# Redistribution of the closing FFN stage: high/low split of the hidden pieces, output-product schedule and final residual sums across VectorE, ScalarE, GpSimd and TensorE

A Trainium2 kernel in raw Bass, reviewed for correctness before it was run.

## The reference

~~~python
import numpy as np
import jax
import jax.numpy as jnp
def _softmax(x, axis=-1):
    return jax.nn.softmax(x, axis=axis)
def _gelu(x):
    return jax.nn.gelu(x, approximate=True)
def _silu(x):
    return jax.nn.silu(x)
def _sigmoid(x):
    return jax.nn.sigmoid(x)
def _layernorm(x, axis=-1, eps=1e-05):
    m = jnp.mean(x, axis=axis, keepdims=True)
    v = jnp.var(x, axis=axis, keepdims=True)
    return (x - m) / jnp.sqrt(v + eps)
def _scatter_add(tgt, idx, src, axis=0):
    return tgt.at[idx].add(src)
def _segment_sum(src, seg, n):
    return jax.ops.segment_sum(src, seg, n)
kernel_name = 'mk_xattn_ffn_d1_seqx_r4_3e3110'
def setup_inputs(seed: int=0):
    np.random.seed(seed)
    _w = jnp.asarray
    def _rec_inputs():
        import jax
        import jax.numpy as jnp
        _rk = jax.random.key(seed)
        x = 7.22e-05 + 1 * jax.random.normal(jax.random.fold_in(_rk, 1), (1, 2048, 256), jnp.float32)
        _lenS = 2048 - jax.random.randint(jax.random.fold_in(_rk, 7), (1,), 0, max(1, 2048 // 4) + 1, jnp.int32)
        _lenS2 = 1601 - jax.random.randint(jax.random.fold_in(_rk, 8), (1,), 0, max(1, 1601 // 4) + 1, jnp.int32)
        _ctx_1024P = jax.random.normal(jax.random.fold_in(_rk, 11), (1, 16, 256), jnp.float32)
        _ctx_1024c = jax.random.dirichlet(jax.random.fold_in(_rk, 511), 0.3 * jnp.ones((16,), jnp.float32), (1, 1601))
        _ctx_1024t = jnp.einsum('bsk,bkd->bsd', _ctx_1024c, _ctx_1024P)
        _ctx_1024t = _ctx_1024t * jax.lax.rsqrt(jnp.mean(jnp.square(_ctx_1024t)) + 1e-12) * 0.953939
        ctx_1024 = 4.13588e-05 + 0.999923 * (_ctx_1024t + 0.3 * jax.random.normal(jax.random.fold_in(_rk, 611), (1, 1601, 256), jnp.float32))
        return (x, ctx_1024)
    x, ctx_1024 = _rec_inputs()
    def _L0_xattn_setup():
        import math
        import jax, jax.numpy as jnp
        import numpy as np
        H = 16
        D_MODEL = 256
        DK = D_MODEL // H
        K_FACTOR = 2
        def _time_delay_agg_inference(v, corr):
            B, _, _, L = v.shape
            top_k = min(int(K_FACTOR * math.log(L)), L)
            mean_value = jnp.mean(corr, axis=(1, 2))
            weights, delay = jax.lax.top_k(mean_value, top_k)
            tmp_corr = jax.nn.softmax(weights, axis=-1)
            idx = (delay[:, :, None] + jnp.arange(L)) % L
            gathered = jnp.take_along_axis(v[:, None], idx[:, :, None, None, :], axis=-1)
            return jnp.einsum('bk,bkhdl->bhdl', tmp_corr, gathered)
        key = jax.random.key(seed)
        ks = jax.random.split(key, 11)
        B, L, D = (4, 512, D_MODEL)
        s = 1.0 / math.sqrt(D)
        return {'queries': jax.random.normal(ks[0], (B, L, D), jnp.float32), 'keys': jax.random.normal(ks[1], (B, L, D), jnp.float32), 'values': jax.random.normal(ks[2], (B, L, D), jnp.float32), 'Wq': jax.random.normal(ks[3], (D, H * DK), jnp.float32) * s, 'bq': jnp.zeros((H * DK,), jnp.float32), 'Wk': jax.random.normal(ks[4], (D, H * DK), jnp.float32) * s, 'bk': jnp.zeros((H * DK,), jnp.float32), 'Wv': jax.random.normal(ks[5], (D, H * DK), jnp.float32) * s, 'bv': jnp.zeros((H * DK,), jnp.float32), 'Wo': jax.random.normal(ks[6], (H * DK, D), jnp.float32) * s, 'bo': jnp.zeros((D,), jnp.float32)}
    _L0_xattn_all = _L0_xattn_setup()
    _L0_xattn_in = {k: v for k, v in _L0_xattn_all.items() if k in ('Wq', 'bq', 'Wk', 'bk', 'Wv', 'bv', 'Wo', 'bo')}
    del _L0_xattn_all
    def _L0_ffn_setup():
        import jax, jax.numpy as jnp
        import numpy as np
        def _ste(w, w_q):
            return w + jax.lax.stop_gradient(w_q - w)
        def quantize_w8_per(w, axis):
            amax = jnp.clip(jnp.max(jnp.abs(w), axis=axis, keepdims=True), 1e-08, None)
            scale = 127.0 / amax
            w_q = jnp.clip(jnp.round(w * scale), -128.0, 127.0) / scale
            return _ste(w, w_q)
        def quantize_a16(x):
            amax = jnp.clip(jnp.max(jnp.abs(x)), 1e-08, None)
            scale = 32767.0 / amax
            x_q = jnp.clip(jnp.round(x * scale), -32768.0, 32767.0) / scale
            return _ste(x, x_q)
        key = jax.random.key(seed)
        k1, k2, k3 = jax.random.split(key, 3)
        d_model, d_ff = (256, 1024)
        x = jax.random.normal(k1, (4, 512, d_model), dtype=jnp.float32)
        W_in = jax.random.normal(k2, (d_model, d_ff), dtype=jnp.float32) / np.sqrt(d_model)
        b_in = jnp.zeros((d_ff,), dtype=jnp.float32)
        W_out = jax.random.normal(k3, (d_ff, d_model), dtype=jnp.float32) / np.sqrt(d_ff)
        b_out = jnp.zeros((d_model,), dtype=jnp.float32)
        return {'x': x, 'W_in': W_in, 'b_in': b_in, 'W_out': W_out, 'b_out': b_out}
    _L0_ffn_all = _L0_ffn_setup()
    _L0_ffn_in = {k: v for k, v in _L0_ffn_all.items() if k in ('W_in', 'b_in', 'W_out', 'b_out')}
    del _L0_ffn_all
    return {'x': x, 'ctx_1024': ctx_1024, 'L0_xattn_Wq': _L0_xattn_in['Wq'], 'L0_xattn_bq': _L0_xattn_in['bq'], 'L0_xattn_Wk': _L0_xattn_in['Wk'], 'L0_xattn_bk': _L0_xattn_in['bk'], 'L0_xattn_Wv': _L0_xattn_in['Wv'], 'L0_xattn_bv': _L0_xattn_in['bv'], 'L0_xattn_Wo': _L0_xattn_in['Wo'], 'L0_xattn_bo': _L0_xattn_in['bo'], 'L0_ffn_W_in': _L0_ffn_in['W_in'], 'L0_ffn_b_in': _L0_ffn_in['b_in'], 'L0_ffn_W_out': _L0_ffn_in['W_out'], 'L0_ffn_b_out': _L0_ffn_in['b_out']}
def reference(x, ctx_1024, L0_xattn_Wq, L0_xattn_bq, L0_xattn_Wk, L0_xattn_bk, L0_xattn_Wv, L0_xattn_bv, L0_xattn_Wo, L0_xattn_bo, L0_ffn_W_in, L0_ffn_b_in, L0_ffn_W_out, L0_ffn_b_out):
    import jax
    import jax.numpy as jnp
    def _L0_xattn_ref(queries, keys, values, Wq, bq, Wk, bk, Wv, bv, Wo, bo):
        import math
        import jax, jax.numpy as jnp
        import numpy as np
        H = 16
        D_MODEL = 256
        DK = D_MODEL // H
        K_FACTOR = 2
        def _time_delay_agg_inference(v, corr):
            B, _, _, L = v.shape
            top_k = min(int(K_FACTOR * math.log(L)), L)
            mean_value = jnp.mean(corr, axis=(1, 2))
            weights, delay = jax.lax.top_k(mean_value, top_k)
            tmp_corr = jax.nn.softmax(weights, axis=-1)
            idx = (delay[:, :, None] + jnp.arange(L)) % L
            gathered = jnp.take_along_axis(v[:, None], idx[:, :, None, None, :], axis=-1)
            return jnp.einsum('bk,bkhdl->bhdl', tmp_corr, gathered)
        B, Lq, _ = queries.shape
        Lk = keys.shape[1]
        q = (queries @ Wq + bq).reshape(B, Lq, H, DK)
        k = (keys @ Wk + bk).reshape(B, Lk, H, DK)
        v = (values @ Wv + bv).reshape(B, Lk, H, DK)
        if Lq > Lk:
            pad = ((0, 0), (0, Lq - Lk), (0, 0), (0, 0))
            k = jnp.pad(k, pad)
            v = jnp.pad(v, pad)
        else:
            k = k[:, :Lq]
            v = v[:, :Lq]
        qt = jnp.transpose(q, (0, 2, 3, 1))
        kt = jnp.transpose(k, (0, 2, 3, 1))
        vt = jnp.transpose(v, (0, 2, 3, 1))
        qf = jnp.fft.rfft(qt)
        kf = jnp.fft.rfft(kt)
        c = qf.real * kf.real + 1j * -(qf.imag * kf.imag)
        corr = jnp.fft.irfft(c, n=Lq).astype(qt.dtype)
        agg = _time_delay_agg_inference(vt, corr)
        out = jnp.transpose(agg, (0, 3, 1, 2)).reshape(B, Lq, H * DK)
        return out @ Wo + bo
    def _L0_ffn_ref(x, W_in, b_in, W_out, b_out):
        import jax, jax.numpy as jnp
        import numpy as np
        def _ste(w, w_q):
            return w + jax.lax.stop_gradient(w_q - w)
        def quantize_w8_per(w, axis):
            amax = jnp.clip(jnp.max(jnp.abs(w), axis=axis, keepdims=True), 1e-08, None)
            scale = 127.0 / amax
            w_q = jnp.clip(jnp.round(w * scale), -128.0, 127.0) / scale
            return _ste(w, w_q)
        def quantize_a16(x):
            amax = jnp.clip(jnp.max(jnp.abs(x)), 1e-08, None)
            scale = 32767.0 / amax
            x_q = jnp.clip(jnp.round(x * scale), -32768.0, 32767.0) / scale
            return _ste(x, x_q)
        W_in_sim = quantize_w8_per(W_in, axis=0)
        W_out_sim = quantize_w8_per(W_out, axis=1)
        x_sim = quantize_a16(x)
        hidden = jax.nn.gelu(x_sim @ W_in_sim + b_in, approximate=False)
        hidden_sim = quantize_a16(hidden)
        out = hidden_sim @ W_out_sim + b_out
        return out
    x = x + _L0_xattn_ref(_layernorm(x, axis=-1), ctx_1024, ctx_1024, L0_xattn_Wq, L0_xattn_bq, L0_xattn_Wk, L0_xattn_bk, L0_xattn_Wv, L0_xattn_bv, L0_xattn_Wo, L0_xattn_bo)
    x = x + _L0_ffn_ref(_layernorm(x, axis=-1), L0_ffn_W_in, L0_ffn_b_in, L0_ffn_W_out, L0_ffn_b_out)
    return x
_drawn_inputs = setup_inputs
def setup_inputs(seed=0):
    import zlib
    import numpy as np
    out = dict(_drawn_inputs(seed))
    spreads = {'L0_xattn_bq': (0.0, 0.1),
     'L0_xattn_bk': (0.0, 0.1),
     'L0_xattn_bv': (0.0, 0.1),
     'L0_xattn_bo': (0.0, 0.1),
     'L0_ffn_b_in': (0.0, 0.1),
     'L0_ffn_b_out': (0.0, 0.1)}
    factors = {}
    for name, (base, spread) in spreads.items():
        noise = np.random.default_rng([zlib.crc32(name.encode()), seed]).standard_normal(out[name].shape)
        drawn = base * np.exp(spread * noise) if base else spread * noise
        out[name] = jnp.asarray(drawn.astype(out[name].dtype))
    for name, factor in factors.items():
        out[name] = (out[name] * factor).astype(out[name].dtype)
    return out
~~~

## The kernel before

This version passed the check below.

Parts that the change does not touch are left out, as marked.

~~~python
import concourse.bass as bass
from concourse import mybir
from contextlib import ExitStack
import numpy as np
T = 2048
TC = 1601
D = 256
FF = 1024
NA, NB = 128, 16
NS, NG, NJ = 64, 16, 4
NM = 32
TOPK = int(2 * np.log(T))
AF = TC // NB
AP = 112
def shape_tables():
    a, b = np.arange(NA), np.arange(NB)
    F = np.zeros((NA, NS, 2))
    for s in range(NS):
        F[:, s, 0] = np.cos(2 * np.pi * ((s * a) % NA) / NA)
        F[:, s, 1] = -np.sin(2 * np.pi * ((s * a) % NA) / NA)
    F[:, 0, 1] = 1.0 - 2.0 * (a % 2)
    U = np.zeros((NS, NM, NB, 2))
    V = np.zeros((NS, NM, NB, 2))
# ... lines 24 to 44 left out
    P = V * (sign / D)[:, :, None, None]
    rows = [AF + 1 if x < TC - AF * NB else AF for x in range(NB)]
    ind = np.stack([F[0:rows[x]].sum(0) for x in range(NB)], 1)
    EK = np.zeros((2, NA, NS, 2))
# ... lines 49 to 55 left out
    out = {
        "F": F.reshape(NA, 128),
        "IN1": np.tile(ind[:, 1].reshape(1, 128), (128, 1)),
        "IN0": np.tile(ind[:, 0].reshape(1, 128), (128, 1)),
        "IND": ind.reshape(NG, 128).T,
        "BO": np.concatenate([np.tile([float(NA), 0.0], NB), np.zeros(96)])[:, None],
        "U": by_row(U), "P": by_row(P),
        "FR": np.tile(F.reshape(NA, NG, NJ, 2).transpose(2, 1, 3, 0).reshape(NS, 256), (2, 1)),
        "J": np.kron(np.eye(NJ), np.ones((NM, NG))),
        "JT": np.concatenate([np.kron(np.eye(NJ), np.ones((NG, NM))), np.zeros((64, 128))], 0),
        "G": np.tile(np.eye(NG), (2 * NJ, 1)),
# ... lines 67 to 82 left out
def build(nc, x, ctx_in, wqT, wkT, wvT, wo, winT, wout, cols, rows, tab, turn, out, at):
    f32, bf16, f16 = mybir.dt.float32, mybir.dt.bfloat16, mybir.dt.float16
    ALU, ACT, AX = mybir.AluOpType, mybir.ActivationFunctionType, mybir.AxisListType
    MAGIC = 12582912.0
    TAKEN = -3.3e38
    NCONST = tab.shape[1]
    es = ExitStack()
    with es:
        SL = 4096
        arena = es.enter_context(nc.sbuf_tensor("arena", [128, 9 * SL], f32))
# ... lines 93 to 98 left out
        BU = slot(4, 2048).rearrange("p (g c) -> p g c", g=NG)
        MIX = slot(4, 2048, 2048).rearrange("p (g c) -> p g c", g=NG)
# ... lines 101 to 104 left out
        H = arena[:, 1 * SL:5 * SL].rearrange("p (f t) -> p f t", f=8)
# ... lines 106 to 110 left out
        def sb(name, shape, dt=f32):
            return es.enter_context(nc.sbuf_tensor(name, shape, dt))
# ... lines 113 to 130 left out
        rowv = sb("rowv", [128, 2 * D])
        scr = sb("scr", [128, 4, 1024])
        scr16 = scr[:].rearrange("p n c -> p (n c)").bitcast(mybir.dt.int16)\
                      .rearrange("p (n c two) -> p n c two", n=4, two=2)[:, :, :, 0]
        winq_t = scr[:, 3, :].bitcast(bf16).rearrange("p (f d) -> p f d", f=8)
        gram = scr[:, 0, 0:512].rearrange("p (g c) -> p g c", g=NG)
        pr1 = scr[:, 0, 512:1024].rearrange("p (g c) -> p g c", g=NG)
        pr2 = scr[:, 1, 0:512].rearrange("p (g c) -> p g c", g=NG)
        own = scr[:, 1, 512:1024]
        ins = sb("ins", [128, NM])
        wide = sb("wide", [128, 2, 512])
# ... lines 142 to 156 left out
        v16, exv, eqv = small(16), small(16), small(16)
        cand = scr[0:NB, 2, 0:256]
        left = scr[0:NB, 2, 256:256 + 128]
        left2 = scr[:, 2, 512:512 + 256]
        r1, r2 = small(16), small(16)
        wx, wm, wom = small(8), small(8), small(8)
        rf, hrf, wg, rwg = small(8), small(8), small(1), small(1)
        ss1, ss2 = small(8), small(8)
        ym, hm, am, yb, hb = small(4), small(17), small(1), small(1), small(1)
        ysc, hsc, sc1, sc2 = small(1), small(1), small(8), small(1)
        a1, a2, a3 = small(1, 1), small(1, 1), small(1, 1)
        ones = sb("ones", [128, 128])
        inv = sb("inv", [1, 128])
        identb = sb("identb", [128, 128], bf16)
        ps = es.enter_context(nc.psum_tensor("ps", [128, 8, 512], f32))
        def sem(name):
            return es.enter_context(nc.semaphore(name))
        names = ("ld_F ld_in ld_turn ld_wqk ld_tab ld_wv ld_win ld_wout ld_col ld_row "
                 "pe dve_link act_link pool_const ind_ready ind0_ready x2b_ready nz_ready "
                 "xh_a xh_d qt_ready wqk_ready u_ready v_ready bq_ready z_ready cb_ready before_ready bias_ready vc_a vh_p rz_ready ss1_ready ss2_ready win_ready winr_ready woutr_ready woutq_ready wvo_ready bvo_ready bvb_ready gram_a gram_d ab_ready own_ready "
                 "mean_ready shift_ready wide_zero cand_ready v16_ready ex_ready eq_ready pre_ready wn_ready "
                 "vh_ready mix_a mix_d os_a os_d tr_a x2_ready sd_ready "
                 "var_ready rs_ready y_a y_d yt_ready am_ready a1_ready ysc_ready winq_ready "
                 "wom_ready wg_ready rf_ready yu_ready yhi_ready yq_ready h_ready hm_ready ha_ready hsc_ready "
                 "yq_scale hhi_first hu_a hu_d hu_p hhi_ready hq_ready o_ready out_done ct_ready ones_ready pool_chain iv_a x2_p y_p yhi_d xt_a xt_d identb_ready").split()
        S = {n: sem(n) for n in names}
        ld_ctx = [sem(f"ld_ctx{i}") for i in range(4)]
        ld_xs = [sem(f"ld_x{i}") for i in range(4)]
        order = []
        order += [("HT", 0)] + [("CD", i) for i in range(8)] + [("GG", 0), ("GG", 1), ("SU", 0)] + [("KP", i) for i in range(4)]
        order += [("XD", i) for i in range(4)] + [("KP", 4), ("KP", 5)] + [("XD", i) for i in range(4, 8)]
        order += [("WVO", 0), ("BVO", 0), ("GR", 0), ("GR", 1), ("KP", 6), ("KP", 7), ("UU", 0), ("GR", 2), ("SZ", 0), ("VP", 0)]
        order += [("UU", 1), ("IN", 0), ("VP", 1), ("IN", 1), ("VP", 2), ("TM", 0), ("VP", 3), ("VP", 4), ("BC", 0)]
        order += [("ME", 0), ("VP", 5), ("VP", 6), ("EQ", 0), ("VP", 7), ("VP", 8), ("EE", 0)] + [("VP", i) for i in range(9, 13)]
        order += [("OO", 0), ("VP", 13), ("OO", 1), ("VP", 14), ("OO", 2), ("VP", 15)] + [("OO", i) for i in range(3, 8)]
        order += [("WB", 0), ("TR", 0), ("WB", 1), ("TR", 1)]
        for i in range(6):
# ... lines 194 to 199 left out
        order += [("M1", i) for i in range(16, 32)] + [("HT", 7), ("HM1", 0), ("HM2", 0), ("HT", 8)]
        order += [("M2", i) for i in range(8)]
        nth = {u: n for n, u in enumerate(order)}
        emptied = {
            "HT": lambda i: [],
            "CD": lambda i: [(S["ct_ready"], i + 1)],
            "GG": lambda i: [(S["v_ready"], i + 1)],
            "SU": lambda i: [(S["u_ready"], 1)],
            "SZ": lambda i: [(S["cb_ready"], 1)],
            "XD": lambda i: [(S["xt_a" if i % 2 == 0 else "xt_d"], i // 2 + 1)],
            "KP": lambda i: [(S["qt_ready"], i + 1)],
            "GR": lambda i: [(S["gram_a"], i + 1), (S["gram_d"], i + 1)],
            "WVO": lambda i: [(S["wvo_ready"], 1)],
            "BVO": lambda i: [(S["bvo_ready"], 1)],
            "UU": lambda i: [(S["ab_ready"], i + 1)],
            "VP": lambda i: [(S["vc_a"], by_act(i))] if i in VP_ACT else [(S["vh_ready"], by_dve(i))],
            "IN": lambda i: [(S["own_ready"], i + 1)],
            "ME": lambda i: [(S["shift_ready"], 1)],
# ... lines 218 to 221 left out
            "TM": lambda i: [(S["mean_ready"], 1)],
            "BC": lambda i: [(S["v16_ready"], 1)],
            "EQ": lambda i: [(S["pre_ready"], 1)],
            "OO": lambda i: [(S["os_a" if i % 2 == 0 else "os_d"], i // 2 + 1)],
            "TR": lambda i: [(S["tr_a"], i + 1)],
            "IV": lambda i: [iv_emptied(i)],
            "TY": lambda i: [(S["yt_ready"], i + 1)],
            "AM1": lambda i: [(S["a1_ready"], 1)],
            "AM2": lambda i: [(S["ysc_ready"], 1)],
            "M1": lambda i: [(S["h_ready"], i + 1)],
            "HM1": lambda i: [(S["ha_ready"], 1)],
            "HM2": lambda i: [(S["hsc_ready"], 1)],
            "M2": lambda i: [(S["o_ready"], i + 1)],
        }
        POOL_SUMS = (4, 6)
        def added(i):
            by_pool = sum(k <= i for k in POOL_SUMS)
            return (S["x2_p"], by_pool) if i in POOL_SUMS else (S["x2_ready"], i + 1 - by_pool)
        def iv_emptied(i):
            return (S["iv_a"], sum(k <= i for k in POOL_SUMS)) if i in POOL_SUMS else added(i)
        Y_BLOCKS = {"y_a": (0, 1, 2, 3, 4, 8, 9, 10, 11, 12), "y_p": (5, 6, 7, 13, 14), "y_d": (15,)}
        def y_done(*blocks):
            counts = [(k, sum(b <= max(blocks) for b in own)) for k, own in Y_BLOCKS.items() if set(own) & set(blocks)]
            return [(S[k], n) for k, n in counts]
        VP_ACT = (1, 2, 3, 4, 5, 6, 7)
        def by_act(i):
            return sum(k <= i for k in VP_ACT)
        def by_dve(i):
            return i + 2 - by_act(i)
        HALVES = (slice(0, 12), slice(12, 16))
        GRAMS = (slice(0, 8), slice(8, 12), slice(12, 16))
        DVE_ROUNDS = (0, 1, 3, 7, 11)
        POOL_ROUNDS = (5, 9, 13)
        def piece(h, n):
            return h[:, n % 8, 1024 * (n // 8):1024 * (n // 8) + 1024]
        def rounded_by(n):
            by_dve, by_pool = sum(k <= n for k in DVE_ROUNDS), sum(k <= n for k in POOL_ROUNDS)
            if n in DVE_ROUNDS:
                return S["hu_d"], by_dve
            return (S["hu_p"], by_pool) if n in POOL_ROUNDS else (S["hu_a"], n + 1 - by_dve - by_pool)
        def bank(stage, i):
            return ps[:, nth[stage, i] % 8, :]
        def filled(eng, stage, i):
            eng.wait_ge(S["pe"], nth[stage, i] + 1)
        def take_bank(pe, stage, i):
# ... lines 267 to 274 left out
        def _(sp):
            n0, n1 = at["F"][1], at["IN0"][1]
            sp.dma_start(tabs[:, 0:n0], tab[:, 0:n0]).then_inc(S["ld_F"], 16)
            for i in range(4):
                sp.dma_start(cx[0:AP, 1024 * i:1024 * i + 1024], ctx_in[i]).then_inc(ld_ctx[i], 16)
            sp.dma_start(colv[:], cols).then_inc(S["ld_col"], 16)
            for w_s, w in ((wqT_s[:, :, 0:D], wqT), (wkT_s, wkT)):
                sp.dma_start(w_s, w.rearrange("(h p) n -> p h n", p=128)).then_inc(S["ld_wqk"], 16)
            for i in range(4):
                if i == 2:
                    sp.dma_start(tabs[:, n0:n1], tab[:, n0:n1]).then_inc(S["ld_in"], 16)
                sp.dma_start(xs[:, 1024 * i:1024 * i + 1024], x[i]).then_inc(ld_xs[i], 16)
            sp.dma_start(wvT_s, wvT.rearrange("(h p) n -> p h n", p=128)).then_inc(S["ld_wv"], 16)
            sp.dma_start(wo_s, wo.rearrange("(h p) n -> p h n", p=128)).then_inc(S["ld_wv"], 16)
            sp.dma_start(tabs[:, n1:NCONST], tab[:, n1:NCONST]).then_inc(S["ld_tab"], 16)
            sp.dma_start(wraw[:, 0:2048].rearrange("p (f d) -> p f d", f=8),
                         winT.rearrange("(f p) d -> p f d", p=128)).then_inc(S["ld_win"], 16)
            sp.dma_start(rowv[:], rows[0:1, :].to_broadcast([128, 2 * D])).then_inc(S["ld_row"], 16)
            sp.dma_start(BU.rearrange("p g c -> p (g c)"), turn).then_inc(S["ld_turn"], 16)
            sp.dma_start(wraw[:, 2048:4096].rearrange("p (f d) -> p f d", f=8),
                         wout.rearrange("(f p) d -> p f d", p=128)).then_inc(S["ld_wout"], 16)
            for i in range(8):
                sp.wait_ge(S["o_ready"], i + 1)
                sp.dma_start(out[i], xs[:, 512 * i:512 * i + 512]).then_inc(S["out_done"], 16)
            sp.wait_ge(S["out_done"], 8 * 16)
        def reciprocal_root(e, lo, hi, chain, first):
            r, n_, w = rs[:, lo:hi], nt[:, lo:hi], mv[:, lo:hi, 1]
            chain(first)
            chain(e.scalar_tensor_tensor(out=n_, in0=w, scalar=1e-5, in1=r, op0=ALU.add, op1=ALU.mult))
            chain(e.scalar_tensor_tensor(out=n_, in0=n_, scalar=-0.5, in1=r, op0=ALU.mult, op1=ALU.mult))
            chain(e.scalar_tensor_tensor(out=r, in0=n_, scalar=1.5, in1=r, op0=ALU.add, op1=ALU.mult))
            return e.scalar_tensor_tensor(out=nmr[:, lo:hi], in0=mv[:, lo:hi, 0], scalar=-1.0, in1=r,
                                          op0=ALU.mult, op1=ALU.mult)
        @block.gpsimd
        def _(pool):
            g = nc.gpsimd
            chained = [0]
            def chain(ins_):
                chained[0] += 1
                ins_.then_inc(S["pool_chain"], 1)
                pool.wait_ge(S["pool_chain"], chained[0])
            g.memset(ones[:], 1.0).then_inc(S["ones_ready"], 1)
            pool.wait_ge(S["ones_ready"], 1)
            g.memset(one, 1.0)
            g.memset(inv[:], 1.0 / 32767.0)
# ... lines 320 to 324 left out
            g.memset(MIX, 0.0).then_inc(S["nz_ready"], 1)
            pool.wait_ge(S["wide_zero"], 1)
            pool.wait_ge(S["nz_ready"], 1)
            pool.wait_ge(S["ld_in"], 16)
            i4 = indr[:].rearrange("p (s b r) -> p s b r", b=NB, r=2)
            g.tensor_copy(i4, tb("IN1").rearrange("p (s r) -> p s r", r=2).unsqueeze(2).to_broadcast([128, NS, NB, 2]))\
             .then_inc(S["ind0_ready"], 1)
            pool.wait_ge(S["ind0_ready"], 1)
            g.tensor_copy(i4[:, :, 0, :], tb("IN0").rearrange("p (s r) -> p s r", r=2)).then_inc(S["ind_ready"], 1)
            pool.wait_ge(S["ind_ready"], 1)
            pool.wait_ge(S["ld_tab"], 16)
            g.tensor_copy(identb[:], tb("I")).then_inc(S["identb_ready"], 1)
            g.tensor_copy(before[:, 0, :], tb("LS"))
            g.tensor_copy(before[:, 1, :], tb("L")).then_inc(S["before_ready"], 1)
            pool.wait_ge(S["identb_ready"], 1)
            pool.wait_ge(S["before_ready"], 1)
            pool.wait_ge(S["bvo_ready"], 1)
            for n, i in enumerate(VP_ACT):
                g.tensor_scalar(bias[:, 256 * n:256 * n + 256], bvo[:], tb("IND")[:, i:i + 1], None, ALU.mult).then_inc(S["bias_ready"], 1)
            pool.wait_ge(S["wn_ready"], 2)
            for n, i in enumerate(VP_ACT):
                pool.wait_ge(S["bias_ready"], n + 1)
                pool.wait_ge(S["vc_a"], n + 1)
                g.tensor_tensor(xh[:, 256 * i:256 * i + 256], xh[:, 256 * i:256 * i + 256], bias[:, 256 * n:256 * n + 256], ALU.add)\
                 .then_inc(S["vh_p"], 1)
            x3 = xs.rearrange("p (b d) -> p b d", b=NB)
            y3 = yn.rearrange("p (b d) -> p b d", b=NB)
            for n, i in enumerate(POOL_SUMS):
                pool.wait_ge(S["iv_a"], n + 1)
                g.tensor_tensor(xs[:, 512 * i:512 * i + 512], scr[:, n, 0:512], xs[:, 512 * i:512 * i + 512], ALU.add).then_inc(S["x2_p"], 1)
            for b in Y_BLOCKS["y_p"]:
                pool.wait_ge(S["rs_ready"], 3 + b // 8)
                g.tensor_scalar(y3[:, b, :], x3[:, b, :], mv[:, b, 0:1], rs[:, b:b + 1], ALU.subtract, ALU.mult).then_inc(S["y_p"], 1)
            pool.wait_ge(S["ld_row"], 16)
            pool.wait_ge(S["yq_ready"], 4)
            g.tensor_tensor(x3, x3, rowv[:, D:2 * D].unsqueeze(1).to_broadcast([128, NB, D]), ALU.add).then_inc(S["x2b_ready"], 1)
            pool.wait_ge(S["hsc_ready"], 1)
            for n in POOL_ROUNDS:
                pool.wait_ge(S["hq_ready"], n - 3)
                g.tensor_scalar(scr[:, n % 4, :], piece(H, n), hsc, MAGIC, ALU.mult, ALU.add).then_inc(S["hu_p"], 1)
        def windows(w):
            return bass.AP(tensor=w.tensor, offset=w.offset + 1, ap=[list(w.ap[0]), [4, 4], [1, 4], [1, NB]])
        def wide_rows(part):
            return wide[:, part, :].rearrange("p (x l b r) -> p r x l b", x=4, l=4, r=2)[:, part]
        def kernel_rows(j, lag):
            return MIX[32 * j:32 * j + 32, :, 32 * j:32 * j + 32].rearrange("p g (x b r) -> p x g b r", x=4, r=2)[:, :, :, 3 - lag, :]
        def spectrum_rows(j, lag):
            o = bank("EE", 0)[32 * lag:32 * lag + 32, :]
            return o.rearrange("p (x j g r) -> p x j g r", x=4, g=NG, j=NJ)[:, :, j]
        def spectrum(h, q):
            return cx[:, h * 2048:(h + 1) * 2048].rearrange("p (b s r) -> p b s r", b=NB, r=2)[:, :, 16 * q:16 * q + 16]
        def spread(buf, h, bq):
            v = buf[:, h * 2048:(h + 1) * 2048].rearrange("p (s b r) -> p b s r", b=NB, r=2)
            return v[:, 4 * bq:4 * bq + 4]
        @block.scalar
        def _(act):
# ... lines 381 to 388 left out
            for i in range(8):
                filled(act, "CD", i)
                a.copy(spread(ct, i % 2, i // 2), bank("CD", i).rearrange("p (b s r) -> p b s r", b=4, r=2)).then_inc(S["ct_ready"], 1)
            x3 = xs.rearrange("p (b d) -> p b d", b=NB)
            xh3 = xh.rearrange("p (b d) -> p b d", b=NB)
            y3 = yn.rearrange("p (b d) -> p b d", b=NB)
# ... lines 395 to 402 left out
            def x_spectrum(*units):
                for i in units:
                    filled(act, "XD", i)
                    a.copy(spread(xt, 0, i // 2), bank("XD", i).rearrange("p (b s r) -> p b s r", b=4, r=2)).then_inc(S["xt_a"], 1)
            def values(*units):
                for i in units:
# ... lines 409 to 471 left out
            for lag in (0, 1):
                for j in range(NJ):
                    ins_ = a.mul(kernel_rows(j, lag), spectrum_rows(j, lag), rz[32 * j:32 * j + 32])
            ins_.then_inc(S["mix_a"], 1)
            for i in range(0, 8, 2):
# ... lines 477 to 501 left out
            def taken(n):
                filled(act, "IV", POOL_SUMS[n])
                a.copy(scr[:, n, 0:512], bank("IV", POOL_SUMS[n])).then_inc(S["iv_a"], 1)
            for i in range(6):
                turned(i)
# ... lines 507 to 520 left out
            act.wait_ge(S["yt_ready"], 2)
            act.wait_ge(S["yq_scale"], 1)
            a.mul(yhi[:, 1, 0:512], yt3[:, 1, 0:512], ysc).then_inc(S["yhi_ready"], 1)
            for c in range(1, 4):
                act.wait_ge(S["yt_ready"], 2 * c + 2)
                a.mul(yhi[:, :, 512 * c:512 * c + 512], yt3[:, :, 512 * c:512 * c + 512], ysc)\
                 .then_inc(S["yhi_ready"], 1)
            act.wait_ge(S["ysc_ready"], 1)
            for n in range(32):
                c, f = n // 8, n % 8
                filled(act, "M1", n)
                a.activation(H[:, f, 512 * c:512 * c + 512], bank("M1", n), ACT.Gelu,
                             bias=colv[:, 6 + f:7 + f], scale=sc1[:, f:f + 1]).then_inc(S["h_ready"], 1)
            act.wait_ge(S["hsc_ready"], 1)
            def rounded(n):
                if n >= 4:
                    act.wait_ge(S["hq_ready"], n - 3)
                a.activation(scr[:, n % 4, :], piece(H, n),
                             ACT.Identity, bias=posM, scale=hsc).then_inc(S["hu_a"], 1)
            def high(n):
                if n == 0:
                    a.mul(piece(Hhi, 0)[:, 0:512], piece(H, 0)[:, 0:512], hrf[:, 0:1]).then_inc(S["hhi_first"], 1)
                    a.mul(piece(Hhi, 0)[:, 512:1024], piece(H, 0)[:, 512:1024], hrf[:, 0:1]).then_inc(S["hhi_ready"], 1)
                    return
                a.mul(piece(Hhi, n), piece(H, n), hrf[:, n % 8:n % 8 + 1]).then_inc(S["hhi_ready"], 1)
            for n in range(16):
                high(n)
                if n < 15 and n + 1 not in DVE_ROUNDS + POOL_ROUNDS:
                    rounded(n + 1)
        @block.vector
        def _(dve):
            v = nc.vector
            linked = [0]
            def link(ins_):
                linked[0] += 1
                ins_.then_inc(S["dve_link"], 1)
                dve.wait_ge(S["dve_link"], linked[0])
            x3 = xs.rearrange("p (b d) -> p b d", b=NB)
            xh3 = xh.rearrange("p (b d) -> p b d", b=NB)
            def vproj(*units):
                for i in units:
                    filled(dve, "VP", i)
                    v.scalar_tensor_tensor(out=xh[:, 256 * i:256 * i + 256], in0=bvo[:], scalar=tb("IND")[:, i:i + 1],
                                           in1=bank("VP", i)[:, 0:256], op0=ALU.mult, op1=ALU.add).then_inc(S["vh_ready"], 1)
            def normalise_x(k):
                dve.wait_ge(S["sd_ready"], k + 1)
# ... lines 567 to 586 left out
            def weighted(*units):
                for i in units:
                    h, c = i % 2, i // 2
                    filled(dve, "KP", i)
                    v.scalar_tensor_tensor(out=qt[:, h * 2048 + c * 512:h * 2048 + c * 512 + 512], in0=indr[:, 512 * c:512 * c + 512],
                                           scalar=ucol[:, h:h + 1], in1=bank("KP", i), op0=ALU.mult, op1=ALU.add)\
                     .then_inc(S["qt_ready"], 1)
            def x_spectrum(*units):
                for k in units:
                    filled(dve, "XD", k)
                    v.tensor_copy(spread(xt, 1, k // 2), bank("XD", k).rearrange("p (b s r) -> p b s r", b=4, r=2))\
                     .then_inc(S["xt_d"], 1)
            dve.wait_ge(S["u_ready"], 1)
            dve.wait_ge(S["ind_ready"], 1)
# ... lines 601 to 610 left out
            link(v.tensor_reduce(wx, win3, AX.X, ALU.max, apply_absolute_value=True))
            link(v.tensor_scalar(wx, wx, 1e-8, None, ALU.max))
            link(v.reciprocal(ss1, wx))
            v.tensor_scalar(ss1, ss1, 127.0, None, ALU.mult).then_inc(S["ss1_ready"], 1)
            x_spectrum(5, 7)
            dve.wait_ge(S["ld_wout"], 16)
            link(v.tensor_reduce(wom, wou3, AX.X, ALU.max, apply_absolute_value=True))
            link(v.tensor_scalar(wom, wom, 1e-8, None, ALU.max))
            v.tensor_reduce(wg, wom, AX.X, ALU.max).then_inc(S["wom_ready"], 1)
            link(v.reciprocal(ss2, wom))
            v.tensor_scalar(ss2, ss2, 127.0, None, ALU.mult).then_inc(S["ss2_ready"], 1)
            link(v.reduce_sum(csum, ct.rearrange("p (h t) -> p h t", h=2)[:, :, 0:32:2], AX.X))
            dve.wait_ge(S["v_ready"], 2)
# ... lines 624 to 644 left out
            def owned(h):
# ... lines 646 to 649 left out
                link(v.tensor_tensor(o.rearrange("s (g c) -> s g c", g=n), bank("IN", h)[p, 0:32 * n].rearrange("s (g c) -> s g c", g=n),
                                     tb("G")[p, gs].unsqueeze(2).to_broadcast([NS, n, NM]), ALU.mult))
                v.tensor_reduce(ins[p, :], o.rearrange("s (g c) -> s c g", g=n), AX.X, ALU.add).then_inc(S["own_ready"], 1)
            dve.wait_ge(S["ld_tab"], 16)
            gram_rows(0)
# ... lines 655 to 659 left out
            filled(dve, "SZ", 0)
            v.tensor_scalar(crow, bank("SZ", 0)[0:1, 0:NB], 1.0 / D, None, ALU.mult).then_inc(S["cb_ready"], 1)
            powers(1)
            weighted_powers(1)
# ... lines 664 to 669 left out
            v.scalar_tensor_tensor(out=xh[:, 0:256], in0=rowv[:, 0:D], scalar=tb("BO"), in1=xh[:, 0:256],
                                   op0=ALU.mult, op1=ALU.add).then_inc(S["vh_ready"], 1)
            filled(dve, "TM", 0)
            tm = bank("TM", 0)[0:NB, 0:128]
# ... lines 674 to 772 left out
            filled(dve, "AM2", 0)
            link(v.tensor_scalar(yb, bank("AM2", 0)[:, 0:1], 1e-8 / 32767.0, None, ALU.max))
            v.reciprocal(ysc, yb).then_inc(S["yq_scale"], 1)
            dve.wait_ge(S["yq_scale"], 1)
            dve.wait_ge(S["yt_ready"], 2)
            yt3 = qt.rearrange("p (h t) -> p h t", h=2)
            v.tensor_scalar(yhi[:, 0, 0:512], yt3[:, 0, 0:512], ysc, None, ALU.mult).then_inc(S["yhi_d"], 1)
            def y_round(c):
                v.tensor_scalar(scr[:, c, :].rearrange("p (h t) -> p h t", h=2), yt3[:, :, 512 * c:512 * c + 512],
                                ysc, MAGIC, ALU.mult, ALU.add).then_inc(S["yu_ready"], 1)
            def y_low(c):
                dve.wait_ge(S["yu_ready"], c + 1)
                v.tensor_tensor(ylo[:, :, 512 * c:512 * c + 512], scr16[:, c, :].rearrange("p (h t) -> p h t", h=2),
                                yhi[:, :, 512 * c:512 * c + 512], ALU.subtract).then_inc(S["yq_ready"], 1)
            y_round(0)
            dve.wait_ge(S["yhi_d"], 1)
            dve.wait_ge(S["yhi_ready"], 1)
            y_low(0)
            link(v.tensor_scalar(yb, yb, 1.0 / 127.0, None, ALU.mult))
            v.tensor_scalar(sc1, wx, yb, None, ALU.mult).then_inc(S["ysc_ready"], 1)
            for c in range(1, 4):
                dve.wait_ge(S["yt_ready"], 2 * c + 2)
# ... lines 795 to 797 left out
            for n in range(16):
# ... lines 799 to 802 left out
                if n == 8:
                    filled(dve, "WG2", 0)
                    link(v.tensor_copy(wg, bank("WG2", 0)[:, 0:1]))
                    link(v.reciprocal(rwg, wg))
                    v.tensor_scalar(rf, wom, rwg, None, ALU.mult).then_inc(S["rf_ready"], 1)
                for k in ((0, 2),) if n < 15 else ((0, 1), (1, 1)):
                    dve.wait_ge(S["h_ready"], 2 * n + k[0] + k[1])
                    ins_ = v.tensor_reduce(hm[:, n + k[0]:n + k[0] + 1], H[:, f + k[0]:f + k[0] + k[1], 512 * c:512 * c + 512],
# ... lines 811 to 813 left out
            filled(dve, "HM1", 0)
            v.reduce_max(a3, bank("HM1", 0)[0:1, 0:128], AX.X).then_inc(S["ha_ready"], 1)
            filled(dve, "HM2", 0)
            link(v.tensor_scalar(hb, bank("HM2", 0)[:, 0:1], 1e-8 / 32767.0, None, ALU.max))
            link(v.reciprocal(hsc, hb))
            v.tensor_scalar(hrf, rf, hsc, None, ALU.mult).then_inc(S["hsc_ready"], 1)
            def rounded(n):
                if n >= 4:
                    dve.wait_ge(S["hq_ready"], n - 3)
                v.tensor_scalar(scr[:, n % 4, :], piece(H, n), hsc, MAGIC, ALU.mult, ALU.add).then_inc(S["hu_d"], 1)
            def low(n):
                f = n % 8
                dve.wait_ge(S["hhi_ready"], n + 1)
                dve.wait_ge(*rounded_by(n))
                part = (Hlo5 if f < 4 else Hlo8)[:, f % 4, 1024 * (n // 8):1024 * (n // 8) + 1024]
                v.scalar_tensor_tensor(out=part, in0=scr16[:, n % 4, :], scalar=rf[:, f:f + 1], in1=piece(Hhi, n),
                                       op0=ALU.mult, op1=ALU.subtract).then_inc(S["hq_ready"], 1)
            def final(i):
                filled(dve, "M2", i)
                v.scalar_tensor_tensor(out=xs[:, 512 * i:512 * i + 512], in0=bank("M2", i), scalar=sc2,
                                       in1=xs[:, 512 * i:512 * i + 512], op0=ALU.mult, op1=ALU.add)\
                 .then_inc(S["o_ready"], 1)
            rounded(0)
            link(v.tensor_scalar(sc2, hb, 1.0 / 127.0, None, ALU.mult))
            link(v.tensor_scalar(sc2, sc2, wg, None, ALU.mult))
            dve.wait_ge(S["x2b_ready"], 1)
            for n in range(16):
                if n + 1 in DVE_ROUNDS:
                    rounded(n + 1)
                low(n)
                if 9 <= n < 13:
                    final(n - 9)
            for i in range(4, 8):
                final(i)
        @block.tensor
        def _(pe):
            t = nc.tensor
            F = tb("F")
            def done(ins_):
                ins_.then_inc(S["pe"], 1)
            def keep_clock(i, n):
                o = take_bank(pe, "HT", i)
                for _ in range(n):
                    last = t.matmul(o[:, 0:256], ones[:].bitcast(bf16)[:, 0:128], ones[:].bitcast(bf16), start=True, stop=True)
                done(last)
            pe.wait_ge(S["ones_ready"], 1)
            keep_clock(0, 20)
            pe.wait_ge(S["ld_F"], 16)
# ... lines 862 to 892 left out
            def x_forward(*units):
                for i in units:
                    bq, h = i // 2, i % 2
                    if h == 0:
                        pe.wait_ge(S["xh_a" if bq % 2 else "xh_d"], bq // 2 + 1)
                    o = take_bank(pe, "XD", i)
                    for k in range(4):
# ... lines 900 to 910 left out
            pe.wait_ge(S["wqk_ready"], 2)
            pe.wait_ge(S["ct_ready"], 8)
            weigh(0, 1, 2, 3)
            x_forward(0, 1, 2, 3)
# ... lines 915 to 927 left out
            done(last)
            pe.wait_ge(S["xt_a"], 4)
            pe.wait_ge(S["xt_d"], 4)
            def gramian(i):
                pe.wait_ge(S["qt_ready"], (4, 6, 8)[i])
# ... lines 933 to 969 left out
            def turn_weights(h):
                pe.wait_ge(S["identb_ready"], 1)
                pe.wait_ge(S["win_ready"], 1)
                o = take_bank(pe, "WB", h).bitcast(bf16)
# ... lines 974 to 1071 left out
            def hidden_units(n, count, c, f):
                o = [take_bank(pe, "M1", n + k) for k in range(count)]
                for h in range(2):
                    if c == 0 and h == 0:
                        pe.wait_ge(S["yhi_d"], 1)
                    else:
                        pe.wait_ge(S["yhi_ready"], c + 1)
                    for k in range(count):
# ... lines 1080 to 1088 left out
            for n in range(4, 32):
                if n == 8:
                    pe.wait_ge(S["wom_ready"], 1)
                    o = take_bank(pe, "WG1", 0)
                    done(t.transpose(o[0:1, 0:128], wg, tb("I")))
                if n == 16:
                    pe.wait_ge(S["wg_ready"], 1)
# ... lines 1096 to 1099 left out
            pe.wait_ge(S["hm_ready"], 1)
            o = take_bank(pe, "HM1", 0)
            done(t.transpose(o[0:1, 0:128], am, tb("I")))
            pe.wait_ge(S["ha_ready"], 1)
            o = take_bank(pe, "HM2", 0)
            done(t.matmul(o[:, 0:1], inv[:], a3, start=True, stop=True))
            keep_clock(8, 8)
            def product(o, k, part, c, f, start=False, stop=False):
                t0 = 128 * (8 * c + k)
                return t.matmul(o[k // 2][:, 256 * (k % 2):256 * (k % 2) + 256], part[:, t0:t0 + 128], woutq[:, f, :],
                                start=start, stop=stop)
            pe.wait_ge(S["woutq_ready"], 1)
            for c in range(2):
                o = [take_bank(pe, "M2", 4 * c + k) for k in range(4)]
                def high_products(f):
                    if c == 0 and f == 0:
                        pe.wait_ge(S["hhi_first"], 1)
                    else:
                        pe.wait_ge(S["hhi_ready"], 8 * c + f + 1)
                    for k in range(8):
                        if c == 0 and f == 0 and k == 4:
                            pe.wait_ge(S["hhi_ready"], 1)
                        product(o, k, Hhi[:, f], c, f, start=(f == 0 and k % 2 == 0))
                def low_products(f):
                    pe.wait_ge(S["hq_ready"], 8 * c + f + 1)
                    for k in range(8):
                        product(o, k, (Hlo5 if f < 4 else Hlo8)[:, f % 4], c, f)
                high_products(0)
                for f in range(1, 7):
                    high_products(f)
                    low_products(f - 1)
                low_products(6)
                pe.wait_ge(S["hhi_ready"], 8 * c + 8)
                pe.wait_ge(S["hq_ready"], 8 * c + 8)
                for k in range(8):
                    product(o, k, Hhi[:, 7], c, 7)
                    last = product(o, k, Hlo8[:, 3], c, 7, stop=(k % 2 == 1))
                    if k % 2:
                        done(last)
def kernel(x, ctx_1024, L0_xattn_Wq, L0_xattn_bq, L0_xattn_Wk, L0_xattn_bk, L0_xattn_Wv, L0_xattn_bv,
           L0_xattn_Wo, L0_xattn_bo, L0_ffn_W_in, L0_ffn_b_in, L0_ffn_W_out, L0_ffn_b_out):
    import concourse.bacc as bacc
    from concourse.bass_utils import run_bass_kernel_spmd
    def cols(v):
        return np.asarray(v).reshape(-1, 128).T
    def pieces(v, n):
        return v.reshape(-1, n, NB * D // n).transpose(1, 0, 2)
    tab, turn, at = shape_tables()
    arrays = {
        "x": pieces(np.asarray(x)[0], 4), "ctx_in": pieces(np.pad(np.asarray(ctx_1024)[0], ((0, AP * NB - TC), (0, 0))), 4), "wqT": np.asarray(L0_xattn_Wq).T, "wkT": np.asarray(L0_xattn_Wk).T,
        "wvT": np.asarray(L0_xattn_Wv).T,
        "wo": L0_xattn_Wo, "winT": np.asarray(L0_ffn_W_in).T, "wout": L0_ffn_W_out,
        "cols": np.concatenate([cols(L0_xattn_bk), cols(L0_xattn_bq), cols(L0_xattn_bv), cols(L0_ffn_b_in)], 1),
        "rows": np.concatenate([np.asarray(L0_xattn_bo), np.asarray(L0_ffn_b_out)])[None],
        "tab": tab, "turn": turn,
    }
    arrays = {k: np.ascontiguousarray(v) for k, v in arrays.items()}
    nc = bacc.Bacc("TRN2", target_bir_lowering=False, num_devices=1)
    aps = {k: nc.dram_tensor(k + "_dram", v.shape, mybir.dt.from_np(v.dtype), kind="ExternalInput").ap()
           for k, v in arrays.items()}
    out = nc.dram_tensor("out_dram", (8, NA, NB * D // 8), mybir.dt.float32, kind="ExternalOutput").ap()
# ... lines 1161 to 1164 left out
~~~

## The change

The change shortens the tail of the kernel after the hidden scale is known. VectorE makes the first high piece in two halves and starts the low pieces at once, while ScalarE starts from piece 1 and GpSimd takes four of the roundings. TensorE takes all eight output banks up front and runs one stream of high and low products over both halves, with the low products two pieces behind. Two of the eight final residual sums go to ScalarE (scaling out of PSUM into `scr`) and GpSimd (adding into `xs`), and the output DMAs wait on whichever engine finished each block.

~~~diff
--- before.py
+++ after.py
@@ -177,9 +177,9 @@
                  "mean_ready shift_ready wide_zero cand_ready v16_ready ex_ready eq_ready pre_ready wn_ready "
                  "vh_ready mix_a mix_d os_a os_d tr_a x2_ready sd_ready "
                  "var_ready rs_ready y_a y_d yt_ready am_ready a1_ready ysc_ready winq_ready "
                  "wom_ready wg_ready rf_ready yu_ready yhi_ready yq_ready h_ready hm_ready ha_ready hsc_ready "
-                 "yq_scale hhi_first hu_a hu_d hu_p hhi_ready hq_ready o_ready out_done ct_ready ones_ready pool_chain iv_a x2_p y_p yhi_d xt_a xt_d identb_ready").split()
+                 "yq_scale hhi_d oc_ready sc2_ready o_p hu_a hu_d hu_p hhi_ready hq_ready o_ready out_done ct_ready ones_ready pool_chain iv_a x2_p y_p yhi_d xt_a xt_d identb_ready").split()
         S = {n: sem(n) for n in names}
         ld_ctx = [sem(f"ld_ctx{i}") for i in range(4)]
         ld_xs = [sem(f"ld_x{i}") for i in range(4)]
         order = []
@@ -230,9 +230,9 @@
             "AM2": lambda i: [(S["ysc_ready"], 1)],
             "M1": lambda i: [(S["h_ready"], i + 1)],
             "HM1": lambda i: [(S["ha_ready"], 1)],
             "HM2": lambda i: [(S["hsc_ready"], 1)],
-            "M2": lambda i: [(S["o_ready"], i + 1)],
+            "M2": lambda i: [],
         }
         POOL_SUMS = (4, 6)
         def added(i):
             by_pool = sum(k <= i for k in POOL_SUMS)
@@ -249,10 +249,14 @@
         def by_dve(i):
             return i + 2 - by_act(i)
         HALVES = (slice(0, 12), slice(12, 16))
         GRAMS = (slice(0, 8), slice(8, 12), slice(12, 16))
-        DVE_ROUNDS = (0, 1, 3, 7, 11)
-        POOL_ROUNDS = (5, 9, 13)
+        DVE_ROUNDS = (0, 1, 3, 7)
+        POOL_ROUNDS = (5, 8, 11, 14)
+        POOL_FINALS = (2, 3)
+        def finished(i):
+            by_pool = sum(k <= i for k in POOL_FINALS)
+            return (S["o_p"], by_pool) if i in POOL_FINALS else (S["o_ready"], i + 1 - by_pool)
         def piece(h, n):
             return h[:, n % 8, 1024 * (n // 8):1024 * (n // 8) + 1024]
         def rounded_by(n):
             by_dve, by_pool = sum(k <= n for k in DVE_ROUNDS), sum(k <= n for k in POOL_ROUNDS)
@@ -292,10 +296,10 @@
             sp.dma_start(rowv[:], rows[0:1, :].to_broadcast([128, 2 * D])).then_inc(S["ld_row"], 16)
             sp.dma_start(BU.rearrange("p g c -> p (g c)"), turn).then_inc(S["ld_turn"], 16)
             sp.dma_start(wraw[:, 2048:4096].rearrange("p (f d) -> p f d", f=8),
                          wout.rearrange("(f p) d -> p f d", p=128)).then_inc(S["ld_wout"], 16)
-            for i in range(8):
-                sp.wait_ge(S["o_ready"], i + 1)
+            for i in (0, 1, 2, 4, 3, 5, 6, 7):
+                sp.wait_ge(*finished(i))
                 sp.dma_start(out[i], xs[:, 512 * i:512 * i + 512]).then_inc(S["out_done"], 16)
             sp.wait_ge(S["out_done"], 8 * 16)
         def reciprocal_root(e, lo, hi, chain, first):
             r, n_, w = rs[:, lo:hi], nt[:, lo:hi], mv[:, lo:hi, 1]
@@ -361,8 +365,12 @@
             pool.wait_ge(S["hsc_ready"], 1)
             for n in POOL_ROUNDS:
                 pool.wait_ge(S["hq_ready"], n - 3)
                 g.tensor_scalar(scr[:, n % 4, :], piece(H, n), hsc, MAGIC, ALU.mult, ALU.add).then_inc(S["hu_p"], 1)
+            for n, i in enumerate(POOL_FINALS):
+                pool.wait_ge(S["oc_ready"], n + 1)
+                g.tensor_tensor(xs[:, 512 * i:512 * i + 512], scr[:, 0, 512 * n:512 * n + 512], xs[:, 512 * i:512 * i + 512], ALU.add)\
+                 .then_inc(S["o_p"], 1)
         def windows(w):
             return bass.AP(tensor=w.tensor, offset=w.offset + 1, ap=[list(w.ap[0]), [4, 4], [1, 4], [1, NB]])
         def wide_rows(part):
             return wide[:, part, :].rearrange("p (x l b r) -> p r x l b", x=4, l=4, r=2)[:, part]
@@ -537,17 +545,19 @@
                     act.wait_ge(S["hq_ready"], n - 3)
                 a.activation(scr[:, n % 4, :], piece(H, n),
                              ACT.Identity, bias=posM, scale=hsc).then_inc(S["hu_a"], 1)
             def high(n):
-                if n == 0:
-                    a.mul(piece(Hhi, 0)[:, 0:512], piece(H, 0)[:, 0:512], hrf[:, 0:1]).then_inc(S["hhi_first"], 1)
-                    a.mul(piece(Hhi, 0)[:, 512:1024], piece(H, 0)[:, 512:1024], hrf[:, 0:1]).then_inc(S["hhi_ready"], 1)
-                    return
                 a.mul(piece(Hhi, n), piece(H, n), hrf[:, n % 8:n % 8 + 1]).then_inc(S["hhi_ready"], 1)
-            for n in range(16):
+            high(1)
+            for n in range(2, 16):
                 high(n)
-                if n < 15 and n + 1 not in DVE_ROUNDS + POOL_ROUNDS:
-                    rounded(n + 1)
+                if n not in DVE_ROUNDS + POOL_ROUNDS:
+                    rounded(n)
+            act.wait_ge(S["sc2_ready"], 1)
+            act.wait_ge(S["hq_ready"], 13)
+            for n, i in enumerate(POOL_FINALS):
+                filled(act, "M2", i)
+                a.mul(scr[:, 0, 512 * n:512 * n + 512], bank("M2", i), sc2).then_inc(S["oc_ready"], 1)
         @block.vector
         def _(dve):
             v = nc.vector
             linked = [0]
@@ -822,9 +832,9 @@
                     dve.wait_ge(S["hq_ready"], n - 3)
                 v.tensor_scalar(scr[:, n % 4, :], piece(H, n), hsc, MAGIC, ALU.mult, ALU.add).then_inc(S["hu_d"], 1)
             def low(n):
                 f = n % 8
-                dve.wait_ge(S["hhi_ready"], n + 1)
+                dve.wait_ge(*(S["hhi_ready"], n) if n else (S["hhi_d"], 2))
                 dve.wait_ge(*rounded_by(n))
                 part = (Hlo5 if f < 4 else Hlo8)[:, f % 4, 1024 * (n // 8):1024 * (n // 8) + 1024]
                 v.scalar_tensor_tensor(out=part, in0=scr16[:, n % 4, :], scalar=rf[:, f:f + 1], in1=piece(Hhi, n),
                                        op0=ALU.mult, op1=ALU.subtract).then_inc(S["hq_ready"], 1)
@@ -832,18 +842,26 @@
                 filled(dve, "M2", i)
                 v.scalar_tensor_tensor(out=xs[:, 512 * i:512 * i + 512], in0=bank("M2", i), scalar=sc2,
                                        in1=xs[:, 512 * i:512 * i + 512], op0=ALU.mult, op1=ALU.add)\
                  .then_inc(S["o_ready"], 1)
+            dve.wait_ge(S["hsc_ready"], 1)
+            for k in range(2):
+                v.tensor_scalar(piece(Hhi, 0)[:, 512 * k:512 * k + 512], piece(H, 0)[:, 512 * k:512 * k + 512], hrf[:, 0:1], None,
+                                ALU.mult).then_inc(S["hhi_d"], 1)
             rounded(0)
+            low(0)
+            rounded(1)
+            low(1)
             link(v.tensor_scalar(sc2, hb, 1.0 / 127.0, None, ALU.mult))
-            link(v.tensor_scalar(sc2, sc2, wg, None, ALU.mult))
+            v.tensor_scalar(sc2, sc2, wg, None, ALU.mult).then_inc(S["sc2_ready"], 1)
+            dve.wait_ge(S["sc2_ready"], 1)
             dve.wait_ge(S["x2b_ready"], 1)
-            for n in range(16):
-                if n + 1 in DVE_ROUNDS:
-                    rounded(n + 1)
+            for n in range(2, 16):
+                if n in DVE_ROUNDS:
+                    rounded(n)
                 low(n)
-                if 9 <= n < 13:
-                    final(n - 9)
+                if n in (10, 12):
+                    final(n // 2 - 5)
             for i in range(4, 8):
                 final(i)
         @block.tensor
         def _(pe):
@@ -1108,35 +1126,41 @@
                 t0 = 128 * (8 * c + k)
                 return t.matmul(o[k // 2][:, 256 * (k % 2):256 * (k % 2) + 256], part[:, t0:t0 + 128], woutq[:, f, :],
                                 start=start, stop=stop)
             pe.wait_ge(S["woutq_ready"], 1)
-            for c in range(2):
-                o = [take_bank(pe, "M2", 4 * c + k) for k in range(4)]
-                def high_products(f):
-                    if c == 0 and f == 0:
-                        pe.wait_ge(S["hhi_first"], 1)
-                    else:
-                        pe.wait_ge(S["hhi_ready"], 8 * c + f + 1)
-                    for k in range(8):
-                        if c == 0 and f == 0 and k == 4:
-                            pe.wait_ge(S["hhi_ready"], 1)
-                        product(o, k, Hhi[:, f], c, f, start=(f == 0 and k % 2 == 0))
-                def low_products(f):
-                    pe.wait_ge(S["hq_ready"], 8 * c + f + 1)
-                    for k in range(8):
-                        product(o, k, (Hlo5 if f < 4 else Hlo8)[:, f % 4], c, f)
-                high_products(0)
-                for f in range(1, 7):
-                    high_products(f)
-                    low_products(f - 1)
-                low_products(6)
-                pe.wait_ge(S["hhi_ready"], 8 * c + 8)
-                pe.wait_ge(S["hq_ready"], 8 * c + 8)
+            outputs = [[take_bank(pe, "M2", 4 * c + k) for k in range(4)] for c in range(2)]
+            def high_products(n):
+                c, f = n // 8, n % 8
+                if n == 0:
+                    pe.wait_ge(S["hhi_d"], 1)
+                else:
+                    pe.wait_ge(S["hhi_ready"], n)
                 for k in range(8):
-                    product(o, k, Hhi[:, 7], c, 7)
-                    last = product(o, k, Hlo8[:, 3], c, 7, stop=(k % 2 == 1))
-                    if k % 2:
+                    if n == 0 and k == 4:
+                        pe.wait_ge(S["hhi_d"], 2)
+                    product(outputs[c], k, Hhi[:, f], c, f, start=(f == 0 and k % 2 == 0))
+            def low_products(n):
+                c, f = n // 8, n % 8
+                pe.wait_ge(S["hq_ready"], n + 1)
+                for k in range(8):
+                    last = product(outputs[c], k, (Hlo5 if f < 4 else Hlo8)[:, f % 4], c, f, stop=(n == 7 and k % 2 == 1))
+                    if n == 7 and k % 2:
                         done(last)
+            high_products(0)
+            high_products(1)
+            for n in range(2, 15):
+                high_products(n)
+                low_products(n - 2)
+            low_products(13)
+            pe.wait_ge(S["hhi_ready"], 15)
+            pe.wait_ge(S["hq_ready"], 16)
+            o = outputs[1]
+            for k in range(8):
+                product(o, k, Hlo8[:, 2], 1, 6)
+                product(o, k, Hhi[:, 7], 1, 7)
+                last = product(o, k, Hlo8[:, 3], 1, 7, stop=(k % 2 == 1))
+                if k % 2:
+                    done(last)
 def kernel(x, ctx_1024, L0_xattn_Wq, L0_xattn_bq, L0_xattn_Wk, L0_xattn_bk, L0_xattn_Wv, L0_xattn_bv,
            L0_xattn_Wo, L0_xattn_bo, L0_ffn_W_in, L0_ffn_b_in, L0_ffn_W_out, L0_ffn_b_out):
     import concourse.bacc as bacc
     from concourse.bass_utils import run_bass_kernel_spmd
~~~

## The check

The check is the build for the chip, then a run in the instruction-level simulator with its race detector on. The run must end, and the outputs must be finite and agree with the reference within bounds. The ways it can end:

A. it passes
B. a data race: two accesses to the same memory (SBUF, PSUM or DRAM) that nothing orders, a PSUM bank conflict among them
C. a semaphore race: a wait that different increments can meet, or an increment or clear that is not ordered with a wait and can change what the wait sees
D. deadlock or hang: instructions wait on each other for ever, whether the build finds the cycle, the simulator stops, or the run times out
E. NaN or inf turns up in an output or on the way
F. wrong values: finite, but they differ from the reference by more than the check allows
G. a read of memory that was never written or still holds another tile's data, or an access out of bounds
H. the build refuses the kernel: no space, an operand or instruction that the hardware rules do not allow, or a check of the builder such as low-precision accumulation
I. the chip stops the program with an error

## The review, before the run

**Rounding slots (`scr[:, n % 4, :]`).** DVE rounds 0, 1, 3, 7; Pool rounds 5, 8, 11, 14; ACT rounds the other eight (2, 4, 6, 9, 10, 12, 13, 15).
- Every round from n=4 waits `hq_ready >= n-3`. That means `low(n-4)`, the slot's last reader, has finished.
- `rounded_by` gives ACT counts 1, 2, 3, 4, 5, 6, 7, 8 for its pieces. For n=9 it is 10-4-2=4, and for n=15 it is 16-4-4=8. Pool counts are 1 to 4 and DVE counts 1 to 4. All match issue order.

**High pieces.** DVE increments `hhi_d` twice for piece 0, and ACT's `high(1)` to `high(15)` bring `hhi_ready` to n.
- `low(n)` waits `hhi_ready >= n`, or `hhi_d >= 2` for n=0. The starred conditional parses as intended.
- PE waits `hhi_d` 1 for k<4 (columns 0–511) and 2 from k=4, matching the halves.
- DVE now writes `Hhi` piece 0 where ACT did. It has seen `h_ready` 32 and HM2 filled, and waits its own `hsc_ready`. It therefore knows of all ACT and PE work that the old writer knew of.

**`low(0)` and `low(1)` before `x2b_ready`.** They now run ahead of that wait.
- The GpSimd add it guards touches only `xs` and `rowv`. `xs` must outlive `Hlo5`, since it is the output, so the two cannot share bytes.
- The visible earlier Pool work on shared buffers reaches DVE through PE or direct waits.

**PSUM banks.** M2 0–3 take the banks of M1 28–31 (`h_ready`). M2 4–7 take those of HT7, HM1 (`ha_ready`), HM2 (`hsc_ready`) and HT8.
- All eight are distinct and nothing takes a bank after M2, so `"M2": lambda i: []` is harmless.
- Taking them early cannot block, because `hsc_ready` depends only on PE work already issued.
- `start` falls on n=0 and n=8, even k only, once per bank. The odd-column half then overwrites on clear bits, as before.

**Products.** Highs 0–14 and lows 0–13 run in the two calls before the loop, the loop and the call after it. Low 14 (`Hlo8[:, 2]`, f=6), high 15 and low 15 run in the last loop. Each appears once. Four `done`s come at n=7 and four at the end, in M2 order. Banks M2 0–3 are not written after low 7.

**Final sums.** ACT waits `sc2_ready`, then `hq_ready` 13, so `low(12)`, the last reader of `scr[:, 0]`, is done. It then waits for M2 2 or 3 to be filled.
- Pool waits `oc_ready` 1 and 2, reads separate 512-column halves and writes xs blocks 2 and 3. DVE writes the other six blocks.
- Pool re-reads its own `x2b` result. DVE waited `x2b_ready` before `low(2)`, and Pool waited `hq_ready` 11, so the two are ordered through DVE.

**Output DMA.** The waits in order are o_ready 1, o_ready 2, o_p 1, o_ready 3, o_p 2, o_ready 4, 5, 6. DVE finishes 0, 1, 4, 5, 6, 7 in that order. Each semaphore has a single incrementing engine.

**Deadlock.** DVE's `final(0)`, after `low(10)`, needs PE past low 7. That needs `hhi_ready` 9 and `hq_ready` 8. ACT passes `high(9)` after waiting at most `hq_ready` 3. Pool's n=14 needs 11, reached by `low(10)`. ACT's `hq_ready` 13 needs `low(12)`, which waits for ACT's own earlier `high(12)` and `rounded(12)`. No cycle was found.

**Operands and numerics.** The DVE scale into `Hhi` has the form already used for `yhi`, and the Pool add has the form of the `x2_p` sum. GpSimd reads only SBUF; per the Trainium skill's "PSUM — Partial Sum Buffer", it has no path to PSUM, and the ACT copy into `scr` respects that. The arithmetic is unchanged apart from rounding. Three net new semaphores leave about 110.

**Least trusted place:** the early `low(0)`/`low(1)` writes into `Hlo5`, because the arena slot map is partly left out.

A 90%, B 4%, C 1%, D 2%, E 0.5%, F 1%, G 0.5%, H 1%, I 0%.

Forecast: A

## The result

The version passed the check. It also gave the right result on a Trainium2 chip.

## Which parts matter

Each of these was run through the same check:

- the change without its part at lines 296 to 297 (from `for i in range(8):`) of the kernel before: failed with a data race ("RaceCondition: Single-core race (core 0) / READ(arena) without proper synchronization with prior op WRITE(arena) which is Pool instruction #46, but this READ is only synchronized with Pool instructions through #45. The current op is SDMA packets on HWDGE queue of SP (qSPDynamicHW) engines 0,1,2,3,4,5,6,7,8,9,10,11,12,13,14,15 (#22 on engine 0). / Prior Instruction I-171 :  PL TensorTensor wait:S[oc_ready]>=1 out=[dt.float32@arena_set+1024:[[36864, 128], [1, 512]]] in=[dt.float32@scr_set:[[4096, 128], [1, 512]], dt.float32@arena_set+1024:[[36864, 128], [1")

## Why

**Output DMAs against the split final sums.** This is the one place that a run decides. Blocks 2 and 3 of `xs` are now finished by GpSimd (`.then_inc(S["o_p"], 1)`), the other six by VectorE on `o_ready`. The new loop waits `sp.wait_ge(*finished(i))`, which gives `o_p` 1 and 2 for blocks 2 and 3, and `o_ready` 1 to 6 for 0, 1, 4, 5, 6, 7. That is VectorE's own order.

With the old loop kept, the DMA of block 2 waits `o_ready` 3. That is VectorE's `final(4)`, which says nothing about the GpSimd add. The detector reported that pair: an SP DMA read of `arena` against the Pool `TensorTensor` with `wait:S[oc_ready]>=1` at offset 1024, which is 512 × 2. The DMA was ordered only through the preceding Pool instruction. By count, the old loop would also have starved, since `o_ready` reaches only 6 and the loop asks for 8. No run shows that; the race was reported.

**Reuse of `scr` slot 0.** ScalarE puts the scaled blocks 2 and 3 in the two halves of `scr[:, 0, :]`. The last reader of that slot is `low(12)`. ScalarE's last rounding, n = 15, waits only for `hq_ready` 12, which is `low(11)`. `filled(act, "M2", i)` needs only low piece 7. So `act.wait_ge(S["hq_ready"], 13)` alone orders this write after `low(12)`. A value of 12 would leave the pair open (not run).

**Rounding slots.** Each round with n ≥ 4 waits `hq_ready` n - 3, so `low(n - 4)` has read the slot. `rounded_by` yields 1 to 4 for VectorE (0, 1, 3, 7), 1 to 4 for GpSimd (5, 8, 11, 14) and 1 to 8 for ScalarE. These match each engine's issue order. A set changed in one place only would shift these counts, but both tuples are read by the issuing loops and by `rounded_by`; only VectorE's `rounded(0)` and `rounded(1)` are written out as calls of their own.

**Shifted high count.** Piece 0 moved to VectorE on `hhi_d`, so ScalarE's first increment is piece 1 and piece n needs `hhi_ready` n. The low step, `high_products` and the last wait (`hhi_ready` 15) all follow. An unshifted `hhi_ready` 16 would never be met (not run).

**Banks.** M2 0 to 3 reuse the banks of M1 28 to 31, and M2 4 to 7 those of HT 7, HM1, HM2 and HT 8. Taking all eight early waits at most for `hsc_ready`, which `hhi_d` follows anyway. No unit comes after M2, so an empty release list is harmless. `start` falls once per bank, on the first product into it. The second column half then overwrites, an idiom the Trainium skill's "PSUM — Partial Sum Buffer" describes. M2 0 to 3 are closed by the four `done` calls at n = 7, which keep the `pe` count in unit order.

**No cycle.** `final(0)` stands after `low(10)` and needs low product 7. That needs `hhi_ready` 9 and `hq_ready` 8. ScalarE reaches `high(9)` having waited at most for `hq_ready` 3, and `low(7)` precedes `final(0)` on VectorE.

**`xs`, `sc2` and the bias add.** VectorE waits `x2b_ready` before `low(2)`. GpSimd's last rounding waits `hq_ready` 11, so its final adds also follow its own bias add. ScalarE reads `sc2` behind `sc2_ready`.

**Not settled.** No run removed the `hq_ready` 13 wait, the shifted counts, the early bank taking or the early `low(0)` and `low(1)`. Parts of the buffer map and `take_bank` are left out above, so those places rest on the pass and on reading.

## On a chip

On a real core a kernel starts from the bit state that an earlier kernel left in PSUM; the Trainium skill's "PSUM — Partial Sum Buffer" says those bits persist and a mistake gives wrong numbers without an error. The code gives every M2 bank a `start` on its first product, and the run on the chip gave the right result.

## The review in hindsight

The forecast was right. The step that carried it for the one place that a run tested was "The waits in order are o_ready 1, o_ready 2, o_p 1, o_ready 3, o_p 2, o_ready 4, 5, 6", joined to "Each semaphore has a single incrementing engine". The run with the old DMA loop raced on block 2, the block whose new wait is `o_p` 1.

The review also found why ScalarE waits for `hq_ready` 13, naming `low(12)` as the last reader of `scr[:, 0]`, and it counted the rounding sets and the `final(0)` chain with numbers.

One thin spot is "The visible earlier Pool work on shared buffers reaches DVE through PE or direct waits", which names no wait. The review did place its least trust near there, in the early `low(0)`/`low(1)` writes; the pass did not contradict it.

## What to carry to other kernels

When part of a loop's output moves to another engine, follow every consumer of that output. A wait on the old engine's counter can still be met, by a later trip's increment, while the moved block is unwritten. Here the old DMA waits raced on the first moved block. For each consumer, name the engine that writes its block and the increment that stands for exactly that block.
